# Transformer block with attention, quantised feed-forward weights and gated low-rank experts

A Trainium2 kernel in raw Bass, and a series of changes to it. Each change is traced through the code, then its result is given.

The kernel gives each engine its own instruction stream over hand-placed SBUF tensors and eight PSUM tensors of one bank each, and named semaphores order the streams. The Sync queue loads inputs in a fixed sequence and stores each output sequence once `y_ready` allows it. A low-rank product `delta` goes into a codebook-quantised weight, while `G` is formed as the product of `moe` and the dequantised `w_ffn`; attention then runs in two halves of four sequences. Most large products are three matmuls on rounded F32R parts: ScalarE writes the `hi` part, and VectorE or GpSimd subtracts to get the `lo` part. TensorE opens each accumulation with a start flag, and a consumer of a bank waits on a semaphore that the last matmul of the group increments.

## The inputs

The reference program's inputs, by name, type and shape:

~~~text
x: float32 [8, 128, 512]
condB_codebook: float32 [8]
itok_B_0_7: int32 [8]
L0_cond_weight: float32 [512, 512]
L0_cond_scale_log: float32 [512, 4, 1]
L0_cond_lora_A: float32 [64, 512]
L0_cond_lora_B: float32 [512, 64]
L0_attn_Wqkv: float32 [512, 384]
L0_attn_bqkv: float32 [384]
L0_attn_Wo: float32 [128, 512]
L0_attn_bo: float32 [512]
L0_cond2_W: float32 [512, 512]
L0_cond2_Wr: float32 [8, 512]
L0_cond2_A: float32 [8, 16, 512]
L0_cond2_B: float32 [8, 512, 16]
L0_ffn_qweight: int32 [512, 512]
L0_ffn_scale: float32 []
L0_ffn_zero_point: float32 []
L0_ffn_bias: float32 [512]
~~~

## The kernel

This version passes the check below. Parts that the changes do not touch are left out, as marked.

~~~python
from contextlib import ExitStack
import concourse.bass as bass
from concourse import mybir
F32 = mybir.dt.float32
F32R = mybir.dt.float32r
I32 = mybir.dt.int32
U32 = mybir.dt.uint32
ALU = mybir.AluOpType
ACT = mybir.ActivationFunctionType
AX = mybir.AxisListType
P = 128
def block_kernel(nc, small_in, lora_in, hl_t, x_t, cond_w, q_t, moe_w, wo_t, exp_b, wqkv, ffn_bias, lang, out):
    BATCH, SEQ, C = out.shape
    CT = C // P
    HALVES = 2
    TPH = BATCH // HALVES
    HT = TPH * SEQ
    PAIRS = BATCH // 2
    PT = 2 * SEQ
    D = wo_t.shape[2]
    RANK = P // 2
    E, R = 8, 16
    ER = E * R
    HL = hl_t.shape[2]
    LEVELS = 8
    CUTS = LEVELS - 1
    GROUPS = CT * CT
    SOFTMAX_SCALE = float(D) ** -0.5
    LORA_SCALE = 32.0 / 64.0
    CUT_GAIN = 2.0 ** 40
    LANG_BIAS = 5.0
    EXPERT_SCALE = 32.0 / 16.0
    CODEBOOK_FLOOR = 1e-8
    WARM_UP = 13
    FILL = 3
    X_LOADS = ("x0", "x0", "x1", "x1", "x2", "x2", "x2", "x2")
    HL_PARTS = ((0, 1), (2, 3), (4,), (5, 6, 7))
    assert SEQ == P and D == P and ER == P and HL == ER + E and HT == 512 and C == 512
    assert x_t.shape == (PAIRS, P, CT, PT)
    with ExitStack() as ctx:
        def sb(name, shape, dt=F32):
            return ctx.enter_context(nc.sbuf_tensor(name, shape, dt))
        def sem(name):
            return ctx.enter_context(nc.semaphore(name))
        SMALL = small_in.shape[1]
        small = sb("small", [P, SMALL])
        cb, ffn_scal = small[:, 0:LEVELS], small[:, LEVELS:LEVELS + 1]
        zero_point = small[:, LEVELS + 1:LEVELS + 2]
        qkv_bias, bo_col = small[:, LEVELS + 2:LEVELS + 5], small[:, LEVELS + 5:LEVELS + 5 + CT]
        scale = small[:, SMALL - GROUPS:SMALL]
        inv_scale = sb("inv_scale", [P, GROUPS])
        ffn_bias_bc = sb("ffn_bias_bc", [P, C])
        lang_i = sb("lang_i", [P, BATCH], I32)
        cb_tmp = sb("cb_tmp", [P, 4])
        levels = sb("levels", [P, LEVELS])
        cuts = sb("cuts", [P, CUTS])
        cut_bias = sb("cut_bias", [P, CUTS])
        ident = sb("ident", [P, P])
        ident_r = sb("ident_r", [P, P], F32R)
        lora = sb("lora", [P, 2, C])
        hlT = sb("hlT", [P, CT, HL])
        xT = sb("xT", [P, PAIRS, CT, PT])
        xT_hi = sb("xT_hi", [P, CT, BATCH * SEQ], F32R)
        xT_lo = sb("xT_lo", [P, CT, BATCH * SEQ], F32R)
        cond_n = sb("cond_n", [P, CT, C])
        q_i = sb("q_i", [P, CT, C], I32)
        moe = sb("moe", [P, CT, C])
        wqkv_n = sb("wqkv_n", [P, CT, 3 * D])
        split_a_hi = sb("split_a_hi", [P, CT, C], F32R)
        split_a_lo = sb("split_a_lo", [P, CT, C], F32R)
        split_b_hi = sb("split_b_hi", [P, CT, C], F32R)
        split_b_lo = sb("split_b_lo", [P, CT, C], F32R)
        G_hi = sb("G_hi", [P, CT, C], F32R)
        G_lo = sb("G_lo", [P, CT, C], F32R)
        wqkv_hi = sb("wqkv_hi", [P, CT, 3 * D], F32R)
        wqkv_lo = sb("wqkv_lo", [P, CT, 3 * D], F32R)
        expb = sb("expb", [P, CT, ER])
        expb_hi = sb("expb_hi", [P, CT, ER], F32R)
        expb_lo = sb("expb_lo", [P, CT, ER], F32R)
        woT = sb("woT", [P, CT, D])
        def as_tiles(ap):
            return ap.rearrange("p (t n) -> p t n", t=CT)
        woT_hi = as_tiles(sb("woT_hi", [P, C], F32R)[:, :])
        woT_lo = as_tiles(sb("woT_lo", [P, C], F32R)[:, :])
        ones = sb("ones", [P, P])
        ones_r = sb("ones_r", [P, P], F32R)
        bo_G = sb("bo_G", [P, C])
        bo_G_hi = sb("bo_G_hi", [P, C], F32R)
        bo_G_lo = sb("bo_G_lo", [P, C], F32R)
        bo_HL = sb("bo_HL", [P, HL])
        Bf_hi = sb("Bf_hi", [P, C], F32R)
        Bf_lo = sb("Bf_lo", [P, C], F32R)
        woG_hi = expb_hi[:, :, :].rearrange("p t n -> p (t n)")
        woG_lo = expb_lo[:, :, :].rearrange("p t n -> p (t n)")
        woHL = sb("woHL", [D, HL])
        boG = sb("boG", [P, C])
        y_bias = ffn_bias_bc
        hl_bias = sb("hl_bias", [P, HL])
        delta = sb("delta", [P, CT, C])
        cond_work = sb("cond_work", [P, 2, CT, C])
        level = cond_work[:, 0, :, :]
        beyond = [cond_work[:, 1, 2 * n:2 * n + 2, :].rearrange("p t n -> p (t n)") for n in range(2)]
        beyond.append(lora[:, :, :].rearrange("p a n -> p (a n)"))
        w_ffn = q_i[:, :, :].bitcast(F32)
        def place(ap, n):
            return ap[:, 2 * n:2 * n + 2, :]
# ... lines 107 to 125 left out
        EARLY = 7
        psum = [ctx.enter_context(nc.psum_tensor(f"psum{b}", [P, 512], F32)) for b in range(8)]
        LOADS = (["small", "lora_b", "lora_a", "hlT", "x0", "x1", "x2", "woT", "exp_b", "wqkv", "ffn_bias", "lang"]
# ... lines 129 to 133 left out
        woG_done = sem("woG_done")
        woHL_done = sem("woHL_done")
        boG_done = sem("boG_done")
        boHL_done = sem("boHL_done")
        xhl_done = sem("xhl_done")
        M_done = sem("M_done")
        qkvT_done = sem("qkvT_done")
        v_done = sem("v_done")
        scores_done = sem("scores_done")
        probsT_done = sem("probsT_done")
        oT_done = sem("oT_done")
        hl_done = sem("hl_done")
        ghT_done = sem("ghT_done")
        y_done = sem("y_done")
        moe_hi_ready = sem("moe_hi_ready")
        w_hi_ready = sem("w_hi_ready")
        expb_hi_ready = sem("expb_hi_ready")
        scale_ready = sem("scale_ready")
        level_set = sem("level_set")
        delta_ready = sem("delta_ready")
        beyond_ready = sem("beyond_ready")
        Bf_hi_ready = sem("Bf_hi_ready")
        woG_hi_ready = sem("woG_hi_ready")
        woT_hi_ready = sem("woT_hi_ready")
        xT_hi_ready = sem("xT_hi_ready")
        G_hi_ready = sem("G_hi_ready")
        hl_raw_ready = sem("hl_raw_ready")
        woHL_ready = sem("woHL_ready")
        boG_ready = sem("boG_ready")
        hl_bias_ready = sem("hl_bias_ready")
        wqkv_hi_ready = sem("wqkv_hi_ready")
        w_eff_hi_ready = sem("w_eff_hi_ready")
        M_hi_ready = sem("M_hi_ready")
        qkvT_ready = sem("qkvT_ready")
        v_ready = sem("v_ready")
        exp_ready = sem("exp_ready")
        probsT_ready = sem("probsT_ready")
        oT_ready = sem("oT_ready")
        oT_hi_ready = sem("oT_hi_ready")
        top_exp_ready = sem("top_exp_ready")
        ghT_hi_ready = sem("ghT_hi_ready")
        dve_step = sem("dve_step")
        levels_ready = sem("levels_ready")
        picks_ready = sem("picks_ready")
        cut_bias_ready = sem("cut_bias_ready")
        w_ready = sem("w_ready")
        w_lo_ready = sem("w_lo_ready")
        ident_r_ready = sem("ident_r_ready")
        norm_first_ready = sem("norm_first_ready")
        picked = sem("picked")
        G_lo_ready = sem("G_lo_ready")
        Bf_lo_ready = sem("Bf_lo_ready")
        woG_lo_ready = sem("woG_lo_ready")
        lang_hot_ready = sem("lang_hot_ready")
        inv_scale_ready = sem("inv_scale_ready")
        wd_ready = sem("wd_ready")
        w_eff_ready = sem("w_eff_ready")
        w_eff_lo_ready = sem("w_eff_lo_ready")
        bo_G_ready = sem("bo_G_ready")
        bo_HL_ready = sem("bo_HL_ready")
        M_lo_ready = sem("M_lo_ready")
        max_ready = sem("max_ready")
        probs_ready = sem("probs_ready")
        oT_lo_ready = sem("oT_lo_ready")
        logits_ready = sem("logits_ready")
        hl_read = sem("hl_read")
        top_diff_ready = sem("top_diff_ready")
        gh_ready = sem("gh_ready")
        ghT_lo_ready = sem("ghT_lo_ready")
        y_ready = sem("y_ready")
        pool_step = sem("pool_step")
        ident_ready = sem("ident_ready")
        ones_ready = sem("ones_ready")
        y_bias_ready = sem("y_bias_ready")
        wd_late_ready = sem("wd_late_ready")
        norm_late_ready = sem("norm_late_ready")
        level_late_set = sem("level_late_set")
        moe_lo_ready = sem("moe_lo_ready")
        expb_lo_ready = sem("expb_lo_ready")
        xT_lo_ready = sem("xT_lo_ready")
        woT_lo_ready = sem("woT_lo_ready")
        wqkv_ready = sem("wqkv_ready")
        hl_x_ready = sem("hl_x_ready")
        stored = sem("stored")
        block = ctx.enter_context(nc.Block())
        @block.sync
        def _(sp):
            def load(name, dst, src):
                sp.dma_start(dst, src).then_inc(loaded[name], 16)
            def load_proj_weights(o):
                load(f"q{o}", q_i[:, o, :], q_t[:, o, :])
                load(f"moe{o}", moe[:, o, :], moe_w[:, o, :])
            load("lora_b", lora[0:RANK, 0, :], lora_in[0:RANK, 0, :])
            load("small", small[:, :], small_in)
            load("cond_w0", cond_n[:, 0:2, :], cond_w[:, 0:2, :])
            load("hlT", hlT[:, :, :], hl_t)
            load("x0", xT[:, 0, :, :], x_t[0])
            load_proj_weights(0)
            load_proj_weights(1)
            load("cond_w1", cond_n[:, 2:4, :], cond_w[:, 2:4, :])
            load_proj_weights(2)
            load_proj_weights(3)
            load("x1", xT[:, 1, :, :], x_t[1])
            load("woT", woT[:, :, :], wo_t)
            load("exp_b", expb[:, :, :], exp_b)
            load("wqkv", wqkv_n[:, :, :], wqkv)
            load("x2", xT[:, 2:4, :, :].rearrange("p h t n -> p h (t n)"), x_t[2:4].rearrange("h p t n -> p h (t n)"))
            load("ffn_bias", ffn_bias_bc[:, :], ffn_bias.partition_broadcast(P))
            load("lang", lang_i[:, :], lang.partition_broadcast(P))
            for b in range(BATCH - 1):
                sp.wait_ge(y_ready, b + 1)
                sp.dma_start(out[b], y_out[:, b, :]).then_inc(stored, 16)
            b = BATCH - 1
            for n in range(2):
                sp.wait_ge(y_ready, b + n + 1)
# ... lines 249 to 251 left out
        def g_block(ap, g):
            return ap[:, g // CT, (g % CT) * P:(g % CT + 1) * P]
        def x_pair(pair):
            return slice(pair * PT, (pair + 1) * PT)
        def half(ap, h):
            return ap[:, 2 * h:2 * h + 2, :].rearrange("p t n -> p (t n)")
        def blocks(h):
            return cond_n[:, 2 * h:2 * h + 2, :].rearrange("p t (g n) -> p (t g) n", n=P)
        def nth(j, h):
            return CUTS * h + j
        @block.scalar
        def _(act):
            def rounded(hi, full, ready):
                act.activation(hi, full, ACT.Copy).then_inc(ready, 1)
            act.dma_start(lora[0:RANK, 1, :], lora_in[0:RANK, 1, :]).then_inc(loaded["lora_a"], 16)
            act.wait_ge(loaded["small"], 16)
            act.activation(scale, scale, ACT.Exp).then_inc(scale_ready, 1)
            def moe_hi(o):
                act.wait_ge(loaded[f"moe{o}"], 16)
                rounded(split_a_hi[:, o, :], moe[:, o, :], moe_hi_ready)
            def w_hi(o):
                act.wait_ge(w_ready, o + 1)
                rounded(split_b_hi[:, o, :], w_ffn[:, o, :], w_hi_ready)
            def set_level():
                act.wait_ge(ones_ready, 1)
                act.wait_ge(levels_ready, 1)
                act.activation(half(level, 0), ones[:, 0:1].to_broadcast([P, 2 * C]), ACT.Identity,
                               bias=levels[:, 0:1], scale=0.0).then_inc(level_set, 1)
# ... lines 280 to 290 left out
            def x_hi(pair):
                act.wait_ge(loaded[X_LOADS[2 * pair]], 16)
                act.wait_ge(loaded[X_LOADS[2 * pair + 1]], 16)
                rounded(xT_hi[:, :, x_pair(pair)], xT[:, pair, :, :], xT_hi_ready)
            def hl_raw(part, bank, at=0):
                ts = HL_PARTS[part]
                act.wait_ge(xhl_done, part + 1)
                act.activation(hl[:, ts[0]:ts[-1] + 1, :],
                               psum[bank][:, at:at + len(ts) * HL].rearrange("p (t n) -> p t n", t=len(ts)),
                               ACT.Copy).then_inc(hl_raw_ready, 1)
            def delta_out(o):
                act.wait_ge(delta_done, o + 1)
                act.activation(delta[:, o, :], psum[o][:, :], ACT.Copy, scale=LORA_SCALE).then_inc(delta_ready, 1)
            def w_eff_hi(o):
                act.wait_ge(w_eff_ready, o + 1)
                rounded(split_a_hi[:, o, :], level[:, o, :], w_eff_hi_ready)
            def wqkv_round(o):
                act.wait_ge(loaded["wqkv"], 16)
                rounded(wqkv_hi[:, o, :], wqkv_n[:, o, :], wqkv_hi_ready)
# ... lines 310 to 364 left out
            def qkv_out(h, which, bank, n):
                act.wait_ge(qkvT_done, n)
                if which == 2:
                    act.activation(vT[:, h, :], psum[bank][:, :], ACT.Copy).then_inc(qkvT_ready, 1)
                else:
                    act.activation((qT, kT)[which][:, h, :], psum[bank][:, :], ACT.Identity,
                                   bias=qkv_bias[:, which:which + 1]).then_inc(qkvT_ready, 1)
            def v_out(h, bank):
                act.wait_ge(v_done, h + 1)
                act.activation(v[:, h, :], psum[bank][:, :], ACT.Copy).then_inc(v_ready, 1)
            def exps(h, bank):
                act.wait_ge(max_ready, h + 1)
                for b in range(TPH):
                    n = TPH * h + b
                    act.activation(probs[:, h, b * P:(b + 1) * P], psum[bank][:, b * P:(b + 1) * P], ACT.Exp,
                                   bias=neg_max[:, n:n + 1], scale=SOFTMAX_SCALE,
                                   accum_out=row_sum[:, n:n + 1]).then_inc(exp_ready, 1)
            def probsT_out(h, bank):
                act.wait_ge(probsT_done, h + 1)
                act.activation(probsT[:, h, :], psum[bank][:, :], ACT.Copy).then_inc(probsT_ready, 1)
            def oT_out(h, bank):
                act.wait_ge(oT_done, h + 1)
                act.activation(oT[:, h, :], psum[bank][:, :], ACT.Identity, bias=qkv_bias[:, 2:3])\
                   .then_inc(oT_ready, 1)
                act.wait_ge(oT_ready, h + 1)
                act.activation(oT_hi[:, h, :], oT[:, h, :], ACT.Copy).then_inc(oT_hi_ready, 1)
            def top_exps(h):
                act.wait_ge(top_diff_ready, h + 1)
                act.activation(top_exp[:, TPH * h:TPH * (h + 1)], top_exp[:, TPH * h:TPH * (h + 1)], ACT.Exp)\
                   .then_inc(top_exp_ready, 1)
            def ghT_out(h, bank):
                act.wait_ge(ghT_done, h + 1)
                act.activation(ghT_hi[:, h, :], psum[bank][:, :], ACT.Copy).then_inc(ghT_hi_ready, 1)
            qkv_out(0, 0, 0, 1)
            qkv_out(0, 1, 1, 2)
            act.wait_ge(woG_done, 1)
            rounded(woG_hi, psum[3][:, :], woG_hi_ready)
            qkv_out(0, 2, 2, 3)
            act.wait_ge(boHL_done, 1)
            act.activation(hl_bias[:, :], psum[1][:, 0:HL], ACT.Copy).then_inc(hl_bias_ready, 1)
            exps(0, 3)
            qkv_out(1, 2, 0, 4)
            v_out(0, 2)
            act.wait_ge(boG_done, 1)
            act.activation(boG[:, :], psum[1][:, :], ACT.Copy).then_inc(boG_ready, 1)
            probsT_out(0, 3)
            qkv_out(1, 1, 2, 5)
            oT_out(0, 0)
            qkv_out(1, 0, 3, 6)
            top_exps(0)
            ghT_out(0, 1)
            exps(1, 0)
            v_out(1, 2)
            hl_raw(3, 3)
            probsT_out(1, 0)
            oT_out(1, 1)
            top_exps(1)
            ghT_out(1, 0)
        @block.gpsimd
        def _(pool):
            steps = [0]
            def alone(ins):
                steps[0] += 1
                ins.then_inc(pool_step, 1)
                pool.wait_ge(pool_step, steps[0])
            def rest(lo, full, hi, ready):
                pool.tensor_tensor(lo, full, hi, ALU.subtract).then_inc(ready, 1)
            alone(pool.memset(ident[:, :], 0.0))
            pool.affine_select(out=ident[:, :], in_=ident[:, :], compare_op=ALU.not_equal, fill=1.0,
                               base=0, pattern=[[-1, P]], channel_multiplier=1).then_inc(ident_ready, 1)
            pool.memset(ones[:, :], 1.0).then_inc(ones_ready, 1)
            for e in range(E):
                pool.memset(expert_no[:, e:e + 1], float(e)).then_inc(ident_ready, 1)
            def x_lo(pair):
                pool.wait_ge(xT_hi_ready, pair + 1)
                rest(xT_lo[:, :, x_pair(pair)], xT[:, pair, :, :], xT_hi[:, :, x_pair(pair)], xT_lo_ready)
            def wqkv_rest(o):
                pool.wait_ge(wqkv_hi_ready, o + 1)
                rest(wqkv_lo[:, o, :], wqkv_n[:, o, :], wqkv_hi[:, o, :], wqkv_ready)
            def moe_rest(o):
                pool.wait_ge(moe_hi_ready, o)
                rest(split_a_lo[:, o, :], moe[:, o, :], split_a_hi[:, o, :], moe_lo_ready)
            moe_rest(1)
            moe_rest(2)
            pool.wait_ge(picked, 3)
            moe_rest(3)
            pool.wait_ge(w_lo_ready, 3)
            pool.wait_ge(loaded["cond_w1"], 16)
            pool.wait_ge(delta_ready, CT)
            pool.tensor_tensor(cond_n[:, 2:4, :], cond_n[:, 2:4, :], delta[:, 2:4, :], ALU.add).then_inc(wd_late_ready, 1)
            pool.wait_ge(wd_late_ready, 1)
            pool.wait_ge(inv_scale_ready, 1)
            pool.tensor_tensor(blocks(1), blocks(1), inv_scale[:, GROUPS // 2:GROUPS].unsqueeze(2).to_broadcast(
                [P, GROUPS // 2, P]), ALU.mult).then_inc(norm_late_ready, 1)
            pool.tensor_copy(half(level, 1), levels[:, 0:1].to_broadcast([P, 2 * C])).then_inc(level_late_set, 1)
            pool.wait_ge(expb_hi_ready, 1)
            rest(expb_lo[:, 1:CT, :], expb[:, 1:CT, :], expb_hi[:, 1:CT, :], expb_lo_ready)
            x_lo(0)
            pool.wait_ge(w_eff_ready, 2)
            x_lo(1)
            wqkv_rest(0)
            pool.wait_ge(w_eff_lo_ready, 2)
            wqkv_rest(1)
            wqkv_rest(2)
            wqkv_rest(3)
            pool.wait_ge(w_eff_lo_ready, CT)
            pool.wait_ge(woT_hi_ready, 1)
            rest(woT_lo, woT[:, :, :], woT_hi, woT_lo_ready)
            x_lo(2)
            x_lo(3)
            def hl_x(part):
                ts = HL_PARTS[part]
                t = slice(ts[0], ts[-1] + 1)
                pool.wait_ge(hl_raw_ready, part + 1)
                pool.wait_ge(hl_bias_ready, 1)
                alone(pool.tensor_tensor(hl[:, t, :], hl[:, t, :],
                                         hl_bias[:, :].unsqueeze(1).to_broadcast([P, len(ts), HL]), ALU.add))
                pool.wait_ge(lang_hot_ready, 1)
                pool.tensor_tensor(hl[:, t, ER:HL], hl[:, t, ER:HL], lang_hot[:, t, :], ALU.add)\
                    .then_inc(hl_x_ready, 1)
            hl_x(0)
            hl_x(1)
            hl_x(2)
            pool.wait_ge(boG_ready, 1)
            pool.wait_ge(loaded["ffn_bias"], 16)
            pool.tensor_tensor(y_bias[:, :], boG[:, :], ffn_bias_bc[:, :], ALU.add).then_inc(y_bias_ready, 1)
            hl_x(3)
        @block.vector
        def _(dve):
            steps = [0]
            def mark(ins):
                steps[0] += 1
                ins.then_inc(dve_step, 1)
                return steps[0]
            def alone(ins):
                dve.wait_ge(dve_step, mark(ins))
            dve.wait_ge(loaded["small"], 16)
            mark(dve.tensor_reduce(cb_tmp[:, 0:1], cb, AX.X, ALU.max))
            alone(dve.tensor_reduce(cb_tmp[:, 1:2], cb, AX.X, ALU.min))
            alone(dve.tensor_scalar(cb_tmp[:, 1:2], cb_tmp[:, 1:2], -1.0, CODEBOOK_FLOOR, ALU.mult, ALU.max))
            alone(dve.tensor_tensor(cb_tmp[:, 2:3], cb_tmp[:, 0:1], cb_tmp[:, 1:2], ALU.max))
            alone(dve.reciprocal(cb_tmp[:, 3:4], cb_tmp[:, 2:3]))
            dve.tensor_scalar(levels[:, :], cb, cb_tmp[:, 3:4], None, ALU.mult).then_inc(levels_ready, 1)
            dve.tensor_scalar(psum[EARLY][:, 0:LEVELS], cb, cb_tmp[:, 3:4], None, ALU.mult).then_inc(picks_ready, 1)
            dve.wait_ge(levels_ready, 1)
            alone(dve.tensor_tensor(cuts[:, :], levels[:, 1:LEVELS], levels[:, 0:CUTS], ALU.add))
            cuts_at = mark(dve.tensor_scalar(cuts[:, :], cuts[:, :], 0.5, None, ALU.mult))
            dve.wait_ge(scale_ready, 1)
            dve.reciprocal(inv_scale[:, :], scale).then_inc(inv_scale_ready, 1)
            def bo_hl():
                dve.wait_ge(loaded["hlT"], 16)
                at = mark(dve.tensor_scalar(bo_HL[:, :], hlT[:, 0, :], bo_col[:, 0:1], None, ALU.mult))
                for c in range(1, CT):
                    dve.wait_ge(dve_step, at)
                    ins = dve.scalar_tensor_tensor(bo_HL[:, :], hlT[:, c, :], bo_col[:, c:c + 1], bo_HL[:, :],
                                                   ALU.mult, ALU.add)
                    if c == CT - 1:
                        ins.then_inc(bo_HL_ready, 1)
                    else:
                        at = mark(ins)
            def keep(j, op, k):
                return mark(dve.tensor_tensor(cuts[:, j:j + 1], cuts[:, j:j + 1], cuts[:, k:k + 1], op))
            def w_full(o):
                dve.wait_ge(loaded[f"q{o}"], 16)
                dve.tensor_scalar(w_ffn[:, o, :], q_i[:, o, :], zero_point, ffn_scal, ALU.subtract, ALU.mult)\
                   .then_inc(w_ready, 1)
            def w_lo(o):
                dve.wait_ge(w_hi_ready, o)
                dve.tensor_tensor(split_b_lo[:, o, :], w_ffn[:, o, :], split_b_hi[:, o, :], ALU.subtract)\
                   .then_inc(w_lo_ready, 1)
            def w_delta_first():
                dve.wait_ge(loaded["cond_w0"], 16)
                dve.wait_ge(delta_ready, 2)
                dve.tensor_tensor(cond_n[:, 0:2, :], cond_n[:, 0:2, :], delta[:, 0:2, :], ALU.add).then_inc(wd_ready, 1)
            def pick(j, h):
                n = nth(j, h)
                dve.wait_ge(beyond_ready, n + 1)
                if n == 0:
# ... lines 543 to 550 left out
            def w_eff(o):
                dve.wait_ge(picked, nth(CUTS - 1, o // 2) + 1)
                for g in range(CT * o, CT * (o + 1)):
                    ins = dve.scalar_tensor_tensor(g_block(level, g), g_block(level, g), scale[:, g:g + 1],
                                                   g_block(delta, g), ALU.mult, ALU.add)
                ins.then_inc(w_eff_ready, 1)
            def w_eff_lo(o):
                dve.wait_ge(w_eff_hi_ready, o + 1)
                dve.tensor_tensor(split_a_lo[:, o, :], level[:, o, :], split_a_hi[:, o, :], ALU.subtract)\
                   .then_inc(w_eff_lo_ready, 1)
            def G_rest(i):
                dve.wait_ge(G_hi_ready, i + 1)
                dve.tensor_tensor(G_lo[:, i, :], psum[i][:, :], G_hi[:, i, :], ALU.subtract).then_inc(G_lo_ready, 1)
# ... lines 564 to 566 left out
            kept = keep(4, ALU.max, 3)
            dve.wait_ge(ident_ready, 1)
            dve.tensor_copy(ident_r[:, :], ident[:, :]).then_inc(ident_r_ready, 1)
            dve.wait_ge(dve_step, kept)
            keep(0, ALU.min, 1)
# ... lines 572 to 621 left out
            alone(dve.tensor_copy(lang_f[:, :], lang_i[:, :]))
            dve.wait_ge(ident_ready, 1 + E)
            alone(dve.tensor_tensor(lang_hot[:, :, :], lang_f[:, :].unsqueeze(2).to_broadcast([P, BATCH, E]),
                                    expert_no[:, :].unsqueeze(1).to_broadcast([P, BATCH, E]), ALU.is_equal))
# ... lines 626 to 642 left out
            def softmax_max(h, bank):
                dve.wait_ge(scores_done, h + 1)
                m = neg_max[:, TPH * h:TPH * (h + 1)]
                alone(dve.tensor_reduce(m, psum[bank][:, :].rearrange("p (b k) -> p b k", b=TPH), AX.X, ALU.max))
                dve.tensor_scalar(m, m, -SOFTMAX_SCALE, None, ALU.mult).then_inc(max_ready, 1)
            def softmax_norm(h):
                dve.wait_ge(exp_ready, TPH * (h + 1))
                s = row_sum[:, TPH * h:TPH * (h + 1)]
                alone(dve.reciprocal(s, s))
                pr = probs[:, h, :].rearrange("p (b k) -> p b k", b=TPH)
                dve.tensor_tensor(pr, pr, s.unsqueeze(2).to_broadcast([P, TPH, P]), ALU.mult).then_inc(probs_ready, 1)
            def o_lo(h):
                dve.wait_ge(oT_hi_ready, h + 1)
                dve.tensor_tensor(oT_lo[:, h, :], oT[:, h, :], oT_hi[:, h, :], ALU.subtract).then_inc(oT_lo_ready, 1)
            def gating(h, banks):
                t0 = TPH * h
                T = slice(t0, t0 + TPH)
                def add_o(pair, cols):
                    p = hl[:, t0 + 2 * pair:t0 + 2 * pair + 2, cols]
                    o = psum[banks[pair]][:, 0:2 * HL].rearrange("p (t n) -> p t n", t=2)[:, :, cols]
                    return dve.tensor_tensor(p, o, p, ALU.add)
# ... lines 664 to 677 left out
                def over_experts(ap):
                    return ap.unsqueeze(2).to_broadcast([P, TPH, E])
# ... lines 680 to 685 left out
                both = mark(dve.tensor_scalar(weight[:, T], top_exp[:, T], 1.0, None, ALU.add))
                dve.wait_ge(dve_step, one)
                mark(dve.tensor_tensor(gate[:, T, :], gate[:, T, :], gate2[:, T, :], ALU.add))
                dve.wait_ge(dve_step, both)
                alone(dve.reciprocal(weight[:, T], weight[:, T]))
                alone(dve.tensor_tensor(gate[:, T, :], gate[:, T, :], over_experts(weight[:, T]), ALU.mult))
                dve.wait_ge(hl_read, 2 * h + 2)
                dve.tensor_tensor(gh[:, h, :].rearrange("p (t e r) -> p t e r", t=TPH, e=E),
                                  hl[:, T, 0:ER].rearrange("p t (e r) -> p t e r", e=E),
                                  gate[:, T, :].unsqueeze(3).to_broadcast([P, TPH, E, R]), ALU.mult)\
                   .then_inc(gh_ready, 1)
            def gh_lo(h, bank):
                dve.wait_ge(ghT_hi_ready, h + 1)
                dve.tensor_tensor(ghT_lo[:, h, :], psum[bank][:, :], ghT_hi[:, h, :], ALU.subtract)\
                   .then_inc(ghT_lo_ready, 1)
            def y_store(t, n=slice(0, C)):
                dve.wait_ge(y_done, t + 1)
                dve.wait_ge(y_bias_ready, 1)
                dve.tensor_tensor(y_out[:, t, n], psum[4 + t % 4][:, n], y_bias[:, n], ALU.add).then_inc(y_ready, 1)
            softmax_max(0, 3)
            softmax_norm(0)
            o_lo(0)
            gating(0, (1, 2))
            softmax_max(1, 0)
            gh_lo(0, 1)
            softmax_norm(1)
            for t in range(TPH):
                y_store(t)
            o_lo(1)
            gating(1, (2, 3))
            gh_lo(1, 0)
            for t in range(TPH, BATCH - 1):
                y_store(t)
            for n in range(2):
                y_store(BATCH - 1, slice(n * C // 2, (n + 1) * C // 2))
        @block.tensor
        def _(pe):
            def three(out_ap, l_hi, l_lo, r_hi, r_lo, first, last):
                pe.matmul(out_ap, l_hi, r_hi, start=first, stop=False)
                pe.matmul(out_ap, l_hi, r_lo, start=False, stop=False)
                return pe.matmul(out_ap, l_lo, r_hi, start=False, stop=last)
            pe.wait_ge(ident_ready, 1)
            def idle_turns(n):
                for _ in range(n):
                    pe.transpose(psum[6][:, 0:P], ident[:, :], ident[:, :])
            idle_turns(WARM_UP)
            pe.wait_ge(loaded["lora_b"], 16)
            pe.wait_ge(loaded["lora_a"], 16)
            for o in range(CT):
                pe.matmul(psum[o][:, :], lora[0:RANK, 0, o * P:(o + 1) * P], lora[0:RANK, 1, :], start=True, stop=True)\
                  .then_inc(delta_done, 1)
            idle_turns(FILL)
            def x_hl(part, bank, batches=None, base=0):
                for t in (batches or HL_PARTS[part]):
                    pe.wait_ge(loaded[X_LOADS[t]], 16)
                    at, s = base + (t - HL_PARTS[part][0]) * HL, slice(t % 2 * SEQ, (t % 2 + 1) * SEQ)
                    for c in range(CT):
                        mm = pe.matmul(psum[bank][:, at:at + HL], xT[:, t // 2, c, s], hlT[:, c, :],
                                       start=(c == 0), stop=(c == CT - 1))
                if t == HL_PARTS[part][-1]:
                    mm.then_inc(xhl_done, 1)
            def G_first():
                pe.wait_ge(w_ready, 1)
                pe.wait_ge(loaded["moe0"], 16)
                for i in range(CT):
                    pe.wait_ge(delta_ready, i + 1)
                    pe.matmul(psum[i][:, :], moe[:, 0, i * P:(i + 1) * P], w_ffn[:, 0, :], start=True, stop=False)
            def G_product(o):
                pe.wait_ge(moe_hi_ready, o)
                pe.wait_ge(w_hi_ready, o)
                for i in range(CT):
                    pe.matmul(psum[i][:, :], split_a_hi[:, o, i * P:(i + 1) * P], split_b_hi[:, o, :],
                              start=False, stop=False)
                pe.wait_ge(w_lo_ready, o)
                for i in range(CT):
                    pe.matmul(psum[i][:, :], split_a_hi[:, o, i * P:(i + 1) * P], split_b_lo[:, o, :],
                              start=False, stop=False)
                pe.wait_ge(moe_lo_ready, o)
                for i in range(CT):
                    s = slice(i * P, (i + 1) * P)
                    pe.matmul(psum[i][:, :], split_a_lo[:, o, s], split_b_hi[:, o, :], start=False, stop=False)
                    if o == CT - 1:
                        pe.matmul(psum[i][:, s], ident_r[:, :], ident_r[:, :], start=False, stop=True)\
                          .then_inc(G_done, 1)
            pe.wait_ge(loaded["hlT"], 16)
            x_hl(0, 4)
            G_first()
            G_product(1)
            G_product(2)
            pe.wait_ge(ident_r_ready, 1)
            G_product(3)
# ... lines 777 to 783 left out
            pe.wait_ge(hl_raw_ready, 1)
            pe.matmul(psum[4][:, :], expb[:, 0, :], w_ffn[:, 0, :], start=True, stop=False)
            pe.wait_ge(expb_lo_ready, 1)
            for o in range(1, CT):
# ... lines 788 to 790 left out
            def y_x(t, channels=range(CT)):
                for c in channels:
                    s = slice(t * SEQ, (t + 1) * SEQ)
                    three(psum[4 + t % 4][:, :], xT_hi[:, c, s], xT_lo[:, c, s], G_hi[:, c, :], G_lo[:, c, :],
                          c == 0, False)
            def y_o(t):
                h, s = t // TPH, slice((t % TPH) * SEQ, (t % TPH + 1) * SEQ)
                three(psum[4 + t % 4][:, :], oT_hi[:, h, s], oT_lo[:, h, s], woG_hi, woG_lo, False, False)
            def y_gh(t):
                h, s = t // TPH, slice((t % TPH) * SEQ, (t % TPH + 1) * SEQ)
                three(psum[4 + t % 4][:, :], ghT_hi[:, h, s], ghT_lo[:, h, s], Bf_hi[:, :], Bf_lo[:, :], False, True)\
                    .then_inc(y_done, 1)
            def M_part(o, i):
                return three(psum[i][:, 0:3 * D], split_a_hi[:, o, i * P:(i + 1) * P], split_a_lo[:, o, i * P:(i + 1) * P],
                             wqkv_hi[:, o, :], wqkv_lo[:, o, :], o == 0, o == CT - 1)
            def wo_G(bank):
                pe.wait_ge(woT_lo_ready, 1)
                for c in range(CT):
                    mm = three(psum[bank][:, :], woT_hi[:, c, :], woT_lo[:, c, :], G_hi[:, c, :], G_lo[:, c, :],
                               c == 0, c == CT - 1)
                mm.then_inc(woG_done, 1)
            pe.wait_ge(G_lo_ready, CT)
            pe.wait_ge(xT_lo_ready, 1)
            pe.wait_ge(hl_raw_ready, 2)
            y_x(1)
            pe.wait_ge(Bf_lo_ready, 1)
            y_x(0)
            pe.wait_ge(woHL_ready, 1)
            pe.wait_ge(hl_raw_ready, 3)
            pe.wait_ge(xT_lo_ready, 2)
            y_x(2)
            for o in range(2):
                pe.wait_ge(wqkv_ready, o + 1)
                pe.wait_ge(w_eff_lo_ready, o + 1)
                for i in range(CT):
                    M_part(o, i)
            pe.wait_ge(picked, HALVES * CUTS)
            y_x(3)
            pe.wait_ge(wqkv_ready, CT)
            for i in range(CT):
                for o in range(2, CT):
                    pe.wait_ge(w_eff_lo_ready, o + 1)
                    mm = M_part(o, i)
                mm.then_inc(M_done, 1)
            def qkv(h, which, bank):
                for i in range(CT):
                    if (h, which) == (0, 0):
                        pe.wait_ge(M_lo_ready, i + 1)
                    m = slice(which * D, (which + 1) * D)
                    s = slice(h * HT, (h + 1) * HT)
                    mm = three(psum[bank][:, :], split_b_hi[:, i, m], split_b_lo[:, i, m], xT_hi[:, i, s],
                               xT_lo[:, i, s], i == 0, i == CT - 1)
                mm.then_inc(qkvT_done, 1)
            def v_rows(h, bank):
                for b in range(TPH):
                    mm = pe.transpose(psum[bank][:, b * P:(b + 1) * P], vT[:, h, b * P:(b + 1) * P], ident[:, :])
                mm.then_inc(v_done, 1)
            def scores(h, bank):
                for b in range(TPH):
                    s = slice(b * P, (b + 1) * P)
                    mm = pe.matmul(psum[bank][:, s], qT[:, h, s], kT[:, h, s], start=True, stop=True)
                mm.then_inc(scores_done, 1)
            def probs_turn(h, bank):
                pe.wait_ge(probs_ready, h + 1)
                for b in range(TPH):
                    s = slice(b * P, (b + 1) * P)
                    mm = pe.transpose(psum[bank][:, s], probs[:, h, s], ident[:, :])
                mm.then_inc(probsT_done, 1)
            def attend(h, bank):
                pe.wait_ge(probsT_ready, h + 1)
                pe.wait_ge(v_ready, h + 1)
                for b in range(TPH):
                    s = slice(b * P, (b + 1) * P)
                    mm = pe.matmul(psum[bank][:, s], v[:, h, s], probsT[:, h, s], start=True, stop=True)
                mm.then_inc(oT_done, 1)
            def o_hl(h, pair, bank):
                for t in range(2):
                    s = slice((2 * pair + t) * P, (2 * pair + t + 1) * P)
                    mm = pe.matmul(psum[bank][:, t * HL:(t + 1) * HL], oT[:, h, s], woHL[:, :], start=True, stop=True)
                mm.then_inc(hl_done, 1)
            def gh_turn(h, bank):
                pe.wait_ge(gh_ready, h + 1)
                for b in range(TPH):
                    s = slice(b * P, (b + 1) * P)
                    mm = pe.transpose(psum[bank][:, s], gh[:, h, s], ident[:, :])
                mm.then_inc(ghT_done, 1)
            qkv(0, 0, 0)
            qkv(0, 1, 1)
            wo_G(3)
            qkv(0, 2, 2)
            pe.wait_ge(qkvT_ready, 2)
            pe.wait_ge(woG_lo_ready, 1)
            scores(0, 3)
            pe.wait_ge(ones_ready, 1)
            pe.wait_ge(bo_HL_ready, 1)
            pe.matmul(psum[1][:, 0:HL], ones[:, :], bo_HL[:, :], start=True, stop=True).then_inc(boHL_done, 1)
            pe.wait_ge(xT_lo_ready, PAIRS)
            qkv(1, 2, 0)
# ... lines 889 to 891 left out
            pe.wait_ge(bo_G_ready, 2)
            pe.matmul(psum[1][:, :], ones_r[:, :], bo_G_hi[:, :], start=True, stop=False)
            pe.matmul(psum[1][:, :], ones_r[:, :], bo_G_lo[:, :], start=False, stop=True).then_inc(boG_done, 1)
            probs_turn(0, 3)
            pe.wait_ge(v_ready, 1)
# ... lines 897 to 948 left out
_INPUTS = ["small", "lora", "hl_t", "x_t", "cond_w", "q_t", "moe_w", "wo_t", "exp_b", "wqkv", "ffn_bias", "lang"]
def layouts(i):
    import numpy as np
    a = {n: np.asarray(v) for n, v in i.items()}
    def tiles(m):
        return m.reshape(-1, P, m.shape[-1]).transpose(1, 0, 2)
    def all_rows(v):
        return np.broadcast_to(v.reshape(1, -1), (P, v.size))
    def columns(v):
        return v.reshape(-1, P).T
# ... lines 959 to 962 left out
    laid = {
        "small": np.concatenate([all_rows(a["condB_codebook"]), all_rows(a["L0_ffn_scale"]),
                                 all_rows(a["L0_ffn_zero_point"]), columns(a["L0_attn_bqkv"]),
                                 columns(a["L0_attn_bo"]),
                                 tiles(a["L0_cond_scale_log"].reshape(ch, -1)).reshape(P, -1)], axis=1),
        "lora": np.stack([np.concatenate([lora_bt, lora_bt]), np.concatenate([lora_a, lora_a])], axis=1),
        "hl_t": tiles(np.concatenate([a["L0_cond2_A"].reshape(n_exp * rank, ch), a["L0_cond2_Wr"]]).T),
        "x_t": x.reshape(pairs, 2 * x.shape[1], ch // P, P).transpose(0, 3, 2, 1),
# ... lines 971 to 980 left out
def kernel(**inputs):
    import concourse.bacc as bacc
    from concourse.bass_utils import run_bass_kernel_spmd
    nc = bacc.Bacc("TRN2", target_bir_lowering=False, num_devices=1)
    arrays = layouts(inputs)
    args = [nc.dram_tensor("in_" + n, a.shape, mybir.dt.from_np(a.dtype), kind="ExternalInput").ap()
            for n, a in arrays.items()]
    out = nc.dram_tensor("out", inputs["x"].shape, F32, kind="ExternalOutput").ap()
    block_kernel(nc, *args, out)
    result = run_bass_kernel_spmd(nc, [{"in_" + n: a for n, a in arrays.items()}], core_ids=[0])
    return result.results[0]["out"]
~~~

## The check

Each version is built for the chip and then run in the instruction-level simulator with its race detector on. The run must end, and the outputs must be finite and agree with the reference within bounds. A version can fail by a data race (a PSUM bank conflict among them), a semaphore race, a deadlock, NaN or inf, wrong values, a read of memory that it has not written, or a refusal by the build. The simulator fills memory that was never written with NaN and refuses most reads of bytes that still belong to an earlier tile.

## Change 1, to the kernel above

~~~diff
--- before.py
+++ after.py
@@ -31,8 +31,8 @@
     LANG_BIAS = 5.0
     EXPERT_SCALE = 32.0 / 16.0
     CODEBOOK_FLOOR = 1e-8
-    WARM_UP = 13
-    FILL = 3
+    WARM_UP = 7
+    FILL = 4
     X_LOADS = ("x0", "x0", "x1", "x1", "x2", "x2", "x2", "x2")
     HL_PARTS = ((0, 1), (2, 3), (4,), (5, 6, 7))
     assert SEQ == P and D == P and ER == P and HL == ER + E and HT == 512 and C == 512
@@ -57,6 +57,7 @@
         cut_bias = sb("cut_bias", [P, CUTS])
         ident = sb("ident", [P, P])
         ident_r = sb("ident_r", [P, P], F32R)
+        blank = sb("blank", [P, P])
         lora = sb("lora", [P, 2, C])
         hlT = sb("hlT", [P, CT, HL])
         xT = sb("xT", [P, PAIRS, CT, PT])
@@ -172,6 +173,7 @@
         oT_hi_ready = sem("oT_hi_ready")
         top_exp_ready = sem("top_exp_ready")
         ghT_hi_ready = sem("ghT_hi_ready")
+        blank_ready = sem("blank_ready")
         dve_step = sem("dve_step")
         levels_ready = sem("levels_ready")
         picks_ready = sem("picks_ready")
@@ -204,6 +206,7 @@
         pool_step = sem("pool_step")
         ident_ready = sem("ident_ready")
         ones_ready = sem("ones_ready")
+        lora_rows_ready = sem("lora_rows_ready")
         y_bias_ready = sem("y_bias_ready")
         wd_late_ready = sem("wd_late_ready")
         norm_late_ready = sem("norm_late_ready")
@@ -498,6 +501,8 @@
                 return steps[0]
             def alone(ins):
                 dve.wait_ge(dve_step, mark(ins))
+            dve.memset(blank[:, :], 0.0).then_inc(blank_ready, 1)
+            dve.memset(lora[RANK:P, :, :], 0.0).then_inc(lora_rows_ready, 1)
             dve.wait_ge(loaded["small"], 16)
             mark(dve.tensor_reduce(cb_tmp[:, 0:1], cb, AX.X, ALU.max))
             alone(dve.tensor_reduce(cb_tmp[:, 1:2], cb, AX.X, ALU.min))
@@ -724,15 +729,16 @@
                 pe.matmul(out_ap, l_hi, r_hi, start=first, stop=False)
                 pe.matmul(out_ap, l_hi, r_lo, start=False, stop=False)
                 return pe.matmul(out_ap, l_lo, r_hi, start=False, stop=last)
-            pe.wait_ge(ident_ready, 1)
+            pe.wait_ge(blank_ready, 1)
             def idle_turns(n):
                 for _ in range(n):
-                    pe.transpose(psum[6][:, 0:P], ident[:, :], ident[:, :])
+                    pe.matmul(psum[6][:, 0:P], blank[:, :], blank[:, :], start=True, stop=True)
             idle_turns(WARM_UP)
             pe.wait_ge(loaded["lora_b"], 16)
             pe.wait_ge(loaded["lora_a"], 16)
+            pe.wait_ge(lora_rows_ready, 1)
             for o in range(CT):
-                pe.matmul(psum[o][:, :], lora[0:RANK, 0, o * P:(o + 1) * P], lora[0:RANK, 1, :], start=True, stop=True)\
+                pe.matmul(psum[o][:, :], lora[:, 0, o * P:(o + 1) * P], lora[:, 1, :], start=True, stop=True)\
                   .then_inc(delta_done, 1)
             idle_turns(FILL)
             def x_hl(part, bank, batches=None, base=0):
@@ -841,6 +847,7 @@
                     mm = three(psum[bank][:, :], split_b_hi[:, i, m], split_b_lo[:, i, m], xT_hi[:, i, s],
                                xT_lo[:, i, s], i == 0, i == CT - 1)
                 mm.then_inc(qkvT_done, 1)
+            pe.wait_ge(ident_ready, 1)
             def v_rows(h, bank):
                 for b in range(TPH):
                     mm = pe.transpose(psum[bank][:, b * P:(b + 1) * P], vT[:, h, b * P:(b + 1) * P], ident[:, :])
~~~

The warm-up turns become matmuls on a zeroed `blank`, their counts change, the delta matmuls read all 128 rows of `lora` with `lora[RANK:P]` zeroed by the Vector engine, and the PE wait on `ident_ready` moves to just before `v_rows`. Two things are to be checked: whether every PE read of `ident` follows its writes, and whether `lora[RANK:P]` holds zeros when the delta matmuls read it.

The idle turns read only `blank`, behind `pe.wait_ge(blank_ready, 1)`. In the printed lines the PE reads `ident` in `v_rows`, `probs_turn` and `gh_turn`, all defined, hence called, below `pe.wait_ge(ident_ready, 1)`. On GpSimd the memset of `ident` goes through `alone`, and the `affine_select` behind it makes the first increment of `ident_ready`; eight `expert_no` memsets follow. The Trainium skill's GPSIMD page has each core take instructions in order and completion come when all eight cores are done, so a count of 1 means `affine_select` has finished. These transposes follow both writes.

`RANK` is 64. The loads `lora_b` and `lora_a` fill rows 0 to 63, each waited for at 16. The Vector memset zeroes rows 64 to 127, and its one increment meets `pe.wait_ge(lora_rows_ready, 1)` above the delta loop. `beyond[2]` reuses all of `lora`, but one matmul reads rows 0 to 127 together, so the order that keeps scratch off rows 0 to 63 covers the zeros. The added products are 0 times 0.

Verdict: it passes the check.

Result: the version passed the check.

## Change 2, on top of change 1

~~~diff
--- before.py
+++ after.py
@@ -729,10 +729,10 @@
                 pe.matmul(out_ap, l_hi, r_hi, start=first, stop=False)
                 pe.matmul(out_ap, l_hi, r_lo, start=False, stop=False)
                 return pe.matmul(out_ap, l_lo, r_hi, start=False, stop=last)
-            pe.wait_ge(blank_ready, 1)
+            pe.wait_ge(ident_ready, 1)
             def idle_turns(n):
                 for _ in range(n):
-                    pe.matmul(psum[6][:, 0:P], blank[:, :], blank[:, :], start=True, stop=True)
+                    pe.transpose(psum[6][:, 0:P], ident[:, :], ident[:, :])
             idle_turns(WARM_UP)
             pe.wait_ge(loaded["lora_b"], 16)
             pe.wait_ge(loaded["lora_a"], 16)
~~~

The idle turns go back to transposes of `ident` into `psum[6]`, and the first PE wait is on `ident_ready` instead of `blank_ready`. Two things are to be checked: whether `ident` is fully written when `ident_ready` reaches 1, and whether the memset of `blank` and its increment of `blank_ready` can stand with no reader and no waiter.

`ident` has two writes on GpSimd. The memset goes through `alone`, which waits for `pool_step`; the `affine_select` after it carries the first increment of `ident_ready`, and eight `expert_no` memsets add 8 more. By the Trainium skill's GPSIMD page each core runs instructions in order and completion needs all eight cores, so a count of 1 means `affine_select` is done on every partition. `pe.wait_ge(ident_ready, 1)` stands above all 7 + 4 turns.

`blank` is a [P, P] tensor of its own. Its memset is the first Vector instruction and waits for nothing; it raises `blank_ready` to 1, where the count stays. The next Vector instruction is the `lora` memset, which does not depend on a reader of `blank`, so no stream is held and no value comes from the unread zeros.

The turns leave copies of `ident` in `psum[6][:, 0:P]`. The `woHL` product later opens `psum[6][:, 0:HL]` with `c == 0` as its start flag, so they are overwritten and not added.

Verdict: it passes the check.

Result: the version passed the check.

## Change 3, on top of change 1

~~~diff
--- before.py
+++ after.py
@@ -732,7 +732,7 @@
             pe.wait_ge(blank_ready, 1)
             def idle_turns(n):
                 for _ in range(n):
-                    pe.matmul(psum[6][:, 0:P], blank[:, :], blank[:, :], start=True, stop=True)
+                    pe.transpose(psum[6][:, 0:P], blank[:, :], blank[:, :])
             idle_turns(WARM_UP)
             pe.wait_ge(loaded["lora_b"], 16)
             pe.wait_ge(loaded["lora_a"], 16)
~~~

The idle turns become PE transposes that take `blank` both as data and as the identity operand, in place of matmuls on `blank`. Two things are to be checked: whether a transpose into `psum[6]` accepts the all-zero `blank` as its identity operand, and whether whatever the idle turns leave in `psum[6]` is overwritten before any result is read from that bank.

`blank` is [P, P] in F32, and `psum[6][:, 0:P]` is 128 F32 columns, the same shapes and type as the transposes through `ident`. The Trainium skill's TensorE page describes a transpose as a matmul in transpose mode, `in.T @ identity`, so the identity is an operand read from SBUF. The Vector memset writes all of `blank`, and its increment meets `pe.wait_ge(blank_ready, 1)` above the turns. Data and identity are both zero, so every output is a finite zero and no unwritten byte is read.

All 7 + 4 turns stand above `x_hl(0, 4)`, and none carries a `then_inc`, so no engine is released by one. `y_x(2)` and `y_x(6)` write `psum[4 + t % 4]`, bank 6, and their first matmul has `c == 0` as start flag over 512 columns. The skill's PSUM page says that such a matmul clears the bank's written bits and overwrites, and that PE writes land in issue order. `y_store` reads the bank after `y_done`, which `y_gh` raises once it has added to that sum.

Verdict: it passes the check.

Result: the version passed the check.
